# A change to a kernel

A Trainium2 kernel in Tile. Each change is traced through the code before it is run; then its result is given, and at the end why.

## The inputs

The reference program's inputs, by name, type and shape:

~~~text
x: float32 [2, 1024, 256]
ctx_1024: float32 [2, 77, 256]
mask_BxS2_bf1: bool [2, 77]
mask_Bx1x1xS2_ik0: int32 [2, 1, 1, 77]
L0_attn_Wq: float32 [256, 256]
L0_attn_Wk: float32 [256, 256]
L0_attn_Wv: float32 [256, 256]
L0_attn_Wo: float32 [256, 256]
L0_attn_W_down_kv: float32 [256, 64]
L0_attn_W_up_k: float32 [64, 256]
L0_attn_W_up_v: float32 [64, 256]
L0_xattn_Wq: float32 [256, 256]
L0_xattn_bq: float32 [256]
L0_xattn_Wk: float32 [256, 256]
L0_xattn_bk: float32 [256]
L0_xattn_Wv: float32 [256, 256]
L0_xattn_bv: float32 [256]
L0_xattn_Wo: float32 [256, 256]
L0_xattn_bo: float32 [256]
L0_ffn_w1: float32 [1024, 256]
L0_ffn_b1: float32 [1024]
L0_ffn_w2: float32 [256, 1024]
L0_ffn_b2: float32 [256]
L1_attn_Wq: float32 [256, 256]
L1_attn_bq: float32 [256]
L1_attn_Wk: float32 [256, 256]
L1_attn_bk: float32 [256]
L1_attn_Wv: float32 [256, 256]
L1_attn_bv: float32 [256]
L1_attn_Wo: float32 [256, 256]
L1_attn_bo: float32 [256]
L1_attn_random_matrix: float32 [16, 64]
L1_xattn_Wq: float32 [256, 256]
L1_xattn_bq: float32 [256]
L1_xattn_Wk: float32 [256, 256]
L1_xattn_bk: float32 [256]
L1_xattn_Wv: float32 [256, 256]
L1_xattn_bv: float32 [256]
L1_xattn_Wo: float32 [256, 256]
L1_xattn_bo: float32 [256]
L1_ffn_Wg: float32 [256, 8]
L1_ffn_bg: float32 [8]
L1_ffn_W1: float32 [8, 256, 1024]
L1_ffn_b1: float32 [8, 1024]
L1_ffn_W2: float32 [8, 1024, 256]
L1_ffn_b2: float32 [8, 256]
~~~

## The kernel

This version passes the check below. Parts that the changes do not touch are left out, as marked.

~~~python
from contextlib import ExitStack
import concourse.bass as bass
import concourse.tile as tile
from concourse import mybir
from concourse.masks import make_identity
from concourse._compat import with_exitstack
F32 = mybir.dt.float32
F32R = mybir.dt.float32r
BF16 = mybir.dt.bfloat16
U8 = mybir.dt.uint8
I32 = mybir.dt.int32
AF = mybir.ActivationFunctionType
# ... lines 13 to 15 left out
P = 128
B, S, D = 2, 1024, 256
H, HD = 16, 16
# ... lines 19 to 21 left out
NM = 64
KC = D // P
TPB = S // P
NT = B * TPB
BLK = 512
TPN = BLK // P
NBLK = S // BLK
NSLOT = 2 * NT + NE - 1
NG = 4
GP = 4
HA = HD + 1
VW = H * HA + 15
CLAMP = 10000.0
SAFE = 1000.0
MAGIC = 12582912.0
LN_EPS = 1e-5
C_BQ0, C_BK0, C_BQ1, C_BK1 = 0, 4, 8, 12
C_ABQ, C_ABK = 16, 18
C_B1 = 20
C_SEL = C_B1 + NE * (FF // P)
C_ROW = C_SEL + 1
C_HEAD = C_ROW + 1
NCOL = C_HEAD + 8
R_BV0, R_BO0, R_FB1, R_FB2 = 0, 256, 512, 1536
R_ABV, R_ABO, R_BV1, R_BO1, R_BG = 1792, 2048, 2304, 2560, 2816
NROW = 2824
@with_exitstack
def decoder_kernel(ctx: ExitStack, tc: tile.TileContext, a: dict, out: bass.AP):
    nc = tc.nc
    const = ctx.enter_context(tc.tile_pool(name="const", bufs=1))
    xpool = ctx.enter_context(tc.tile_pool(name="x", bufs=1))
    small = ctx.enter_context(tc.tile_pool(name="small", bufs=4))
    act = ctx.enter_context(tc.tile_pool(name="act", bufs=2))
    dram = ctx.enter_context(tc.tile_pool(name="dram", bufs=1, space=bass.MemoryType.DRAM))
    xn_rows = dram.tile([NT * P, D], F32, tag="xn_rows", name="xn_rows")
    def big():
        return ps_big.tile([P, 2, 512], F32, tag="big", name="big")
    def mm():
        return ps_mm.tile([P, 512], F32, tag="mm", name="mm")
    def tp():
        return ps_tp.tile([P, 512], F32, tag="tp", name="tp")
    xs = [xpool.tile([P, D], F32, tag=f"x{t}", name=f"x{t}") for t in range(NT)]
# ... lines 64 to 75 stand in the diff
        return (
            load_w(pool, f"x{l}_wq", NG * P),
            load_w(pool, f"x{l}_wk", NG * P),
            load_w(pool, f"x{l}_wv", D),
            load_w(pool, f"x{l}_wo", D),
        )
    ident = const.tile([P, P], F32, tag="ident", name="ident")
    make_identity(nc, ident)
    ident_h = const.tile([P, P], BF16, tag="ident_h", name="ident_h")
    nc.vector.tensor_copy(ident_h, ident)
    ones = const.tile([P, P], F32, tag="ones", name="ones")
    nc.gpsimd.memset(ones, 1.0)
    eps = const.tile([P, 1], F32, tag="eps", name="eps")
    nc.gpsimd.memset(eps, LN_EPS)
    def layernorm(b, put):
        mv = small.tile([P, TPB, 2], F32, tag="mv", name="mv")
        for i in range(TPB):
            st = small.tile([P, 6], F32, tag="st", name="st")
            nc.vector.bn_stats(st, xs[b * TPB + i])
            nc.vector.bn_aggr(mv[:, i, :], st)
        rstd = small.tile([P, TPB], F32, tag="rstd", name="rstd")
        nc.scalar.activation(rstd, mv[:, :, 1], AF.Sqrt, bias=eps)
        nc.vector.reciprocal(rstd, rstd)
        for i in range(TPB):
            xn = act.tile([P, D], F32, tag="xn", name="xn")
            nc.vector.tensor_scalar(
                xn, xs[b * TPB + i], mv[:, i, 0:1], rstd[:, i : i + 1], ALU.subtract, ALU.mult
            )
            put(i, xn)
    def layernorm_T(b, pool, tag):
        blocks = [pool.tile([P, KC, BLK], F32, tag=tag, name=tag) for _ in range(NBLK)]
        def put(i, xn):
# ... lines 108 to 110 left out
            n, j = divmod(i, TPN)
            nc.any.tensor_copy(
                blocks[n][:, :, j * P : (j + 1) * P],
                pt[:, : KC * P].rearrange("p (c t) -> p c t", c=KC),
            )
        layernorm(b, put)
        return blocks
    def add_row(t, off):
        nc.gpsimd.tensor_tensor(xs[t], xs[t], rows[:, off : off + D], ALU.add)
    def project_out(t, o, w):
        pt = tp()
        for c in range(KC):
            nc.tensor.transpose(pt[:, c * P : (c + 1) * P], o[:, c * P : (c + 1) * P], ident)
        oT = act.tile([P, KC, P], F32, tag="oT", name="oT")
        nc.any.tensor_copy(oT, pt[:, : KC * P].rearrange("p (c t) -> p c t", c=KC))
        pm = mm()
        for c in range(KC):
            nc.tensor.matmul(
                pm[:, :D], lhsT=oT[:, c, :], rhs=w[:, c, :], start=(c == 0), stop=(c == KC - 1)
            )
        nc.vector.tensor_tensor(xs[t], xs[t], pm[:, :D], ALU.add)
    def softmax_out(t, pv, w):
        pv3 = pv[:, : H * HA].rearrange("p (h e) -> p h e", e=HA)
        rden = small.tile([P, H, 1], F32, tag="rden", name="rden")
        nc.vector.reciprocal(rden, pv3[:, :, HD:HA])
        o = act.tile([P, H, HD], F32, tag="o", name="o")
        nc.vector.tensor_tensor(o, pv3[:, :, :HD], rden.to_broadcast([P, H, HD]), ALU.mult)
        project_out(t, o.rearrange("p h e -> p (h e)"), w)
    flag_t = const.tile([1, 1], I32, tag="flag_t", name="flag_t")
    with ExitStack() as ph:
# ... lines 141 to 154 stand in the diff
        wq = load_w(wp, "a0_wq", D)
        cols = const.tile([P, NCOL], F32, tag="cols", name="cols")
        nc.sync.dma_start(out=cols, in_=a["cols"])
        load_x(1)
        wo = load_w(wp, "a0_wo", D)
        e = wp.tile([P, 2, S], F32, tag="e", name="e")
        e_i = tw.tile([P, S], I32, tag="yf", name="e_i", bufs=1)
        nc.gpsimd.iota(e_i, pattern=[[1, S]], base=0, channel_multiplier=0)
        nc.vector.tensor_copy(e[:, 0, :], e_i)
        nc.scalar.activation(e[:, 1, :], e[:, 0, :], AF.Exp, scale=0.01 * 0.01)
        nc.scalar.activation(e[:, 0, :], e[:, 0, :], AF.Exp, scale=-0.01 * 0.01)
        QR, KR = 3, 2
# ... lines 167 to 194 stand in the diff
        for m in range(KC):
            for c in range(KC):
                nc.tensor.matmul(
                    pm[:, m * NM : (m + 1) * NM], lhsT=wkT[:, c, m * P : (m + 1) * P],
                    rhs=wd[:, c, :], start=(c == 0), stop=(c == KC - 1),
# ... lines 200 to 211 stand in the diff
                    ALU.subtract, ALU.mult,
                )
                pt = psum()
                for c in range(KC):
                    nc.tensor.transpose(
# ... lines 217 to 230 stand in the diff
            def qk(which, m, n):
                ns = slice(n * BLK, (n + 1) * BLK)
                pm = psum()
                if which:
                    nc.tensor.matmul(
                        pm, lhsT=wuk[:, m * P : (m + 1) * P], rhs=latT[:, ns],
                        start=True, stop=True,
                    )
# ... lines 239 to 245 stand in the diff
                nc.vector.scalar_tensor_tensor(
                    yf, pm.unsqueeze(1).to_broadcast([P, 2, BLK]), 1.0 if which else 1.0 / 16.0,
                    e[:, :, ns], ALU.mult, ALU.mult,
                )
                nc.vector.tensor_reduce(
                    amax[:, which, b * KC + m, n : n + 1], pm, AX.X, ALU.max,
                    apply_absolute_value=True,
                )
                yh = tw.tile([P, 2, BLK], F32R, tag="yh", name="yh")
                nc.scalar.copy(yh, yf)
                yl = tw.tile([P, 2, BLK], F32R, tag="yl", name="yl", bufs=1)
                nc.gpsimd.tensor_tensor(yl, yf, yh.bitcast(F32), ALU.subtract)
# ... lines 258 to 264 stand in the diff
            def vals(i):
                pm = psum()
                nc.tensor.matmul(
                    pm[:, :D], lhsT=latT[:, i * P : (i + 1) * P], rhs=wuv, start=True, stop=True
                )
                nc.scalar.copy(
# ... lines 271 to 284 stand in the diff
            src = kd[b][4 * g : 4 * g + 4].rearrange("(a s) r n v t -> s r a n v t", s=2)
            for s in range(2):
                nc.sync.dma_start(out=t[64 * s : 64 * s + RK].bitcast(F32), in_=src[s])
        units = [(b, g, n) for b in range(B) for g in range(NG) for n in range(NBLK)]
        def load_q(u):
            b, g, n = units[u]
# ... lines 291 to 302 stand in the diff
            if (qt, p, s, half) == (0, 0, 0, 0):
                tops[u] = small.tile([P, TPN, 4, 2], F32, tag="tops", name="tops", bufs=2)
            pm = ps_x.tile([P, 512], F32, tag="x", name="x")
            cut = min(max((n * TPN + qt + 1) * P - half * 512, 0), 512)
            for v, lo, hi in ((LOWER, 0, cut), (UPPER, cut, 512)):
                if hi > lo:
                    q, k = stacks(u, p, s, v)
                    nc.tensor.matmul(
                        pm[:, lo:hi], lhsT=q[:, qt * P : (qt + 1) * P],
                        rhs=k[:, half, lo:hi], start=True, stop=True,
                    )
            nc.vector.tensor_reduce(
                tops[u][:, qt, 2 * p + s, half : half + 1], pm, AX.X, ALU.max
            )
        def max_end(u):
            top = tops.pop(u)
            mx = small.tile([P, TPN, 4, 1], F32, tag="mx", name="mx")
            nc.vector.tensor_reduce(mx, top, AX.X, ALU.max)
            pm = ps_m.tile([P, 512], F32, tag="m", name="m")
            for qt in range(TPN):
# ... lines 323 to 336 stand in the diff
        def exp_job(u, step, j):
            b, g, n = units[u]
            p, s = divmod(j, 2)
            ps = ps_e.tile([P, 2, 512], F32, tag="e", name="e")
            psf = ps.rearrange("p a b -> p (a b)")
            pt = ptp.tile([P, 1024], F32, tag="pT", name="pT")
            if step < 2:
                v = (UPPER, LOWER)[n]
                q, k = stacks(u, p, s, v)
                for i in range(2):
                    kt = (1 - n) * TPN + 2 * step + i
                    nc.tensor.matmul(
                        ps[:, i, :], lhsT=k[:, kt // TPN, kt % TPN * P : (kt % TPN + 1) * P], rhs=q,
                        start=True, stop=True,
                    )
                nc.scalar.activation(pt, psf, AF.Exp)
            else:
                tt = step - 2
                kt = n * TPN + tt
                cut = (tt + 1) * P
                q, k = stacks(u, p, s, UPPER)
                nc.tensor.matmul(
                    ps[:, 0, 512 - cut :], lhsT=k[:, n, tt * P : cut], rhs=q[:, :cut],
                    start=True, stop=True,
                )
                q, k = stacks(u, p, s, LOWER)
                nc.tensor.matmul(
                    ps[:, 1, : 640 - cut], lhsT=k[:, n, tt * P : cut],
# ... lines 365 to 374 left out
                    out=d, in_=d, pattern=[[1, P]], compare_op=ALU.is_ge, fill=0.0, base=0,
                    channel_multiplier=-1,
                )
            pts[u, step, j] = pt
        pvs = {}
        def pv_job(u, step, i):
            b, g, n = units[u]
            if (step, i) == (0, 0):
                pvs[u] = ps_v.tile([P, 512], F32, tag="pv", name="pv")
            pv = pvs[u]
            if step < 2:
                kt = (1 - n) * TPN + 2 * step + i
                src, dst = slice(i * 512, (i + 1) * 512), slice(0, 512)
            else:
                tt = step - 2
                kt = n * TPN + tt
                cut = (tt + 1) * P
                src, dst = ((slice(0, cut), slice(0, cut)),
                            (slice(cut, 640), slice(cut - P, 512)))[i]
            for j in range(4):
                h = 4 * g + j
                nc.tensor.matmul(
                    pv[32 * j : 32 * j + 32, dst],
                    lhsT=vas[b][:, kt, h * HA : h * HA + 32],
                    rhs=pts[u, step, j][:, src],
                    start=(step == 0 and i == 0),
                    stop=(step == STEPS - 1 and i == 1),
                )
# ... lines 403 to 409 stand in the diff
            outs[u] = oT
        def norm_job(u):
            b, g, n = units[u]
            oT = outs.pop(u)
            pm = ps_m.tile([P, 512], F32, tag="m", name="m")
            for qt in range(TPN):
                nc.tensor.transpose(
# ... lines 417 to 426 stand in the diff
                rden.to_broadcast([P, TPN, 4, HD]),
                ALU.mult,
# ... lines 429 to 435 stand in the diff
            nc.scalar.copy(oT, pm[:, : KC * P].rearrange("p (c t) -> p c t", c=KC))
            for c in range(KC):
                nc.tensor.matmul(
                    pm[:, D : 2 * D], lhsT=oT[:, c, :], rhs=wo[:, c, :],
                    start=(c == 0), stop=(c == KC - 1),
                )
            t = b * TPB + i
            nc.vector.tensor_tensor(xs[t], xs[t], pm[:, D : 2 * D], ALU.add)
        def stats(b):
            mv = lp.tile([P, TPB, 2], F32, tag=f"mv{b}", name=f"mv{b}")
            for i in range(TPB):
                st = small.tile([P, 6], F32, tag="st", name="st")
                nc.vector.bn_stats(st, xs[b * TPB + i])
                nc.vector.bn_aggr(mv[:, i, :], st)
            rstd = lp.tile([P, TPB], F32, tag=f"rs{b}", name=f"rs{b}")
            nc.scalar.activation(rstd, mv[:, :, 1], AF.Sqrt, bias=eps)
            nc.vector.reciprocal(rstd, rstd)
            return mv, rstd
        turn = [0]
        def psum_first():
            turn[0] += 1
            if turn[0] % 3 == 0:
                return ps_m.tile([P, 512], F32, tag="m", name="m")
            return ps_x.tile([P, 512], F32, tag="x", name="x")
# ... lines 460 to 467 stand in the diff
        load_q(0)
        load_q(1)
        st1 = stats(1)
        for job in jobs[NFIRST:]:
            job()
        MAXES = [
            (qt, p, s, half)
            for qt in range(TPN) for p in range(2) for half in range(2) for s in range(2)
        ]
        todo = []
        def maxima(k):
            for _ in range(k):
                if todo:
                    job = todo.pop(0)
                    job()
        def add_maxima(u):
            if u < len(units):
                todo.extend(lambda m=m: max_job(u, *m) for m in MAXES)
                todo.append(lambda: max_end(u))
        for u in range(2):
            add_maxima(u)
        maxima(len(MAXES) + 1)
        LEAD = 8
        maxima(LEAD)
        late = []
        pend = []
        for u in range(len(units) + 1):
            if u < len(units):
                b, g, n = units[u]
                if u + 2 < len(units):
                    load_q(u + 2)
                if n == 0 and u + 2 < len(units):
# ... lines 500 to 514 stand in the diff
                         lambda u=u, step=step: pv_job(u, step, 1)]
# ... lines 516 to 527 stand in the diff
                while late:
                    late.pop(0)()
                norm_job(u - 1)
                for i in range(TPB):
                    proj_job(B - 1, i)
        am = small.tile([P, 2, B * KC, 1], F32, tag="am", name="am")
        nc.vector.tensor_reduce(am, amax, AX.X, ALU.max)
        nc.vector.tensor_tensor(am[:, 0], am[:, 0], am[:, 1], ALU.mult)
        pm = ps_m.tile([P, 512], F32, tag="m", name="m")
        for c in range(B * KC):
            nc.tensor.matmul(
                pm[:1, 8 * c : 8 * c + 8], lhsT=am[:, 0, c, :], rhs=cols[:, C_HEAD : C_HEAD + 8],
                start=True, stop=True,
            )
        top = small.tile([1, 1], F32, tag="gtop", name="gtop")
        nc.vector.tensor_reduce(top, pm[:1, : 8 * B * KC], AX.X, ALU.max)
        nc.vector.tensor_scalar(top, top, 16.0 * SAFE, None, ALU.is_le)
        nc.vector.tensor_scalar(top, top, -1.0, 1.0, ALU.mult, ALU.add)
        nc.vector.tensor_copy(flag_t, top)
    ps_big = ctx.enter_context(tc.tile_pool(name="ps_big", bufs=2, space=PSUM))
    ps_tp = ctx.enter_context(tc.tile_pool(name="ps_tp", bufs=2, space=PSUM))
    ps_mm = ctx.enter_context(tc.tile_pool(name="ps_mm", bufs=2, space=PSUM))
    const2 = ctx.enter_context(tc.tile_pool(name="const2", bufs=1))
    rows = const2.tile([P, NROW], F32, tag="rows", name="rows")
    nc.sync.dma_start(out=rows, in_=a["rows"].to_broadcast([P, NROW]))
    ctxT = load_w(const2, "ctxT", B * SK)
    mask0 = const2.tile([P, B * SK], U8, tag="mask0", name="mask0")
    nc.sync.dma_start(out=mask0, in_=a["mask0"].to_broadcast([P, B * SK]))
    mask1 = const2.tile([P, B * SK], I32, tag="mask1", name="mask1")
    nc.sync.dma_start(out=mask1, in_=a["mask1"].to_broadcast([P, B * SK]))
    wg = load_w(const2, "m_wg", NE)
    mb2 = load_w(const2, "m_b2", D, rows=NE)
    x0_ctx = ctx.enter_context(ExitStack())
    x0p = x0_ctx.enter_context(tc.tile_pool(name="x0p", bufs=1, side="right"))
    x_w = [load_xw(x0p, 0)]
    def general_attention():
        with ExitStack() as ph:
            wp = ph.enter_context(tc.tile_pool(name="a0w", bufs=1))
            for b in range(B):
                load_x(b)
            wk = load_w(wp, "a0_wk", D)
            wv = load_w(wp, "a0_wv", D)
            wd = load_w(wp, "a0_wd", NM)
            wuk = load_w(wp, "a0_wuk32", NG * P, rows=NM)
            wuv = load_w(wp, "a0_wuv", D, rows=NM)
            wq = load_w(wp, "a0_wq32", NG * P)
            wo = load_w(wp, "a0_wo", D)
            BAND = S + S - P
            band_i = wp.tile([P, BAND], I32, tag="band_i", name="band_i")
            nc.gpsimd.iota(band_i, pattern=[[1, BAND]], base=-(S - P), channel_multiplier=-1)
            band = wp.tile([P, BAND], F32, tag="band", name="band")
# ... lines 579 to 581 left out
            kvp = ph.enter_context(tc.tile_pool(name="a0kv", bufs=1))
            qp = ph.enter_context(tc.tile_pool(name="a0q", bufs=2))
            sp = ph.enter_context(tc.tile_pool(name="a0s", bufs=3))
            ptp = ph.enter_context(tc.tile_pool(name="a0pt", bufs=2))
# ... lines 586 to 589 left out
            def a0_scores(qz, kT, i, h):
                g, j = divmod(h, GP)
# ... lines 592 to 600 left out
                s = sp.tile([P, S], F32, tag="s", name="s")
# ... lines 602 to 605 left out
                off = S - P - i * P
                nc.vector.tensor_tensor_reduce(
                    out=s,
                    in0=s,
                    in1=band[:, off : off + S],
# ... lines 611 to 620 left out
            def a0_values(s, va, pv, h):
                pT = ptp.tile([P, TPB, P], F32, tag="pT", name="pT")
                for half in range(2):
# ... lines 624 to 629 left out
                    nc.scalar.copy(
# ... lines 631 to 642 left out
            for k in range(2):
                qz = kvp.tile([P, NG, GP, QT * P], F32, tag=f"qz{k}", name=f"qz{k}")
                nc.gpsimd.memset(qz, 0.0)
                qzs.append(qz)
            def a0_queries(xT, k):
                n, j = divmod(k * QT, TPN)
                for g in range(NG):
                    pm = mm()
                    for c in range(KC):
                        nc.tensor.matmul(
                            pm[:, : QT * P],
                            lhsT=wq[:, c, g * P : (g + 1) * P],
                            rhs=xT[n][:, c, j * P : (j + QT) * P],
# ... lines 656 to 658 left out
                    for jj in range(GP):
                        r = slice(32 * jj, 32 * jj + 32)
# ... lines 661 to 663 left out
            for b in range(B):
                xT = layernorm_T(b, qp, "xT")
                kT = kvp.tile([P, NG, S], F32, tag="kT", name="kT")
                va = kvp.tile([P, TPB, H, HA], F32, tag="va", name="va")
                nc.gpsimd.memset(va[:, :, :, HD:HA], 1.0)
                for n in range(NBLK):
                    kvT = kvp.tile([P, KC, BLK], F32, tag="kvT", name="kvT")
                    for m in range(KC):
                        pm = mm()
                        for w_i, w in enumerate((wk, wv)):
                            for c in range(KC):
                                nc.tensor.matmul(
                                    pm,
                                    lhsT=w[:, c, m * P : (m + 1) * P],
                                    rhs=xT[n][:, c, :],
# ... lines 679 to 682 left out
                    latT = qp.tile([NM, BLK], F32, tag="latT", name="latT")
                    pm = mm()
                    for c in range(KC):
                        nc.tensor.matmul(
                            pm[:NM, :], lhsT=wd[:, c, :], rhs=kvT[:, c, :],
                            start=(c == 0), stop=(c == KC - 1),
                        )
                    nc.any.tensor_copy(latT, pm[:NM, :])
                    for g in range(NG):
# ... lines 692 to 695 left out
                        nc.any.tensor_copy(kT[:, g, n * BLK : (n + 1) * BLK], pm)
                    for j in range(TPN):
# ... lines 698 to 702 left out
                        nc.any.tensor_copy(
                            va[:, n * TPN + j, :, :HD],
                            pm[:, :D].rearrange("p (h e) -> p h e", e=HD),
                        )
                a0_queries(xT, 0)
                ahead = []
                units = [(i, h) for i in range(TPB) for h in range(H)]
                LOOK = 2
                pv = None
                for u in range(len(units) + LOOK):
                    if u < len(units):
                        i, h = units[u]
                        k = i // QT
                        if h == 0 and i % QT == 0 and (k + 1) * QT < TPB:
                            a0_queries(xT, k + 1)
                        ahead.append(a0_scores(qzs[k % 2], kT, i, h))
                    if u >= LOOK:
# ... lines 720 to 725 left out
                        if h == H - 1:
                            pending.append((b * TPB + i, pv))
# ... lines 728 to 731 left out
    def xattn_prep(l, pool, mask_raw, neg):
# ... lines 733 to 745 left out
        for b in range(B):
            pm = mm()
            pm3 = pm[:, : NG * SK].rearrange("p (g k) -> p g k", k=SK)
            for g in range(NG):
# ... lines 750 to 757 left out
            kf = pool.tile([P, NG, SK], F32, tag="kf", name="kf")
            nc.vector.tensor_tensor(
                kf,
                pm3,
                cols[:, c_bk : c_bk + NG].unsqueeze(2).to_broadcast([P, NG, SK]),
                ALU.add,
            )
            nc.vector.tensor_tensor(
                kf, kf, m[:, b : b + 1, :].to_broadcast([P, NG, SK]), ALU.mult
            )
            nc.vector.tensor_tensor(
                kf, kf, mneg[:, b : b + 1, :].to_broadcast([P, NG, SK]), ALU.add
            )
            kb = pool.tile([P, NG, GP, SK], F32, tag=f"kb{b}", name=f"kb{b}")
# ... lines 772 to 776 left out
            keys.append(kb)
# ... lines 778 to 786 left out
            va = pool.tile([SK, H, HA], F32, tag=f"xva{b}", name=f"xva{b}")
            nc.gpsimd.memset(va[:, :, HD:HA], 1.0)
            nc.vector.tensor_tensor(
                va[:, :, :HD],
                pm[:SK, :D].rearrange("p (h e) -> p h e", e=HD),
                rows[:SK, r_bv : r_bv + D].rearrange("p (h e) -> p h e", e=HD),
                ALU.add,
            )
            vals.append(va)
        return keys, vals
    def xattn(l, mask_raw, neg):
        wq, _, _, wo = x_w[l]
        c_bq = (C_BQ0, C_BQ1)[l]
        r_bo = (R_BO0, R_BO1)[l]
        HH = H // 2
        with ExitStack() as ph:
            cp = ph.enter_context(tc.tile_pool(name=f"x{l}c", bufs=1))
            wk_p = ph.enter_context(tc.tile_pool(name=f"x{l}p", bufs=2))
            keys, vals = xattn_prep(l, cp, mask_raw, neg)
            pending = []
            def scores(qT, kb, j, half):
# ... lines 808 to 821 left out
                nc.vector.tensor_tensor(
                    s.rearrange("p (g j) k -> p g j k", j=GP),
                    ps4,
                    mx.to_broadcast([P, 2, GP, SK]),
# ... lines 826 to 850 left out
            for b in range(B):
                xT = layernorm_T(b, wk_p, "xT")
# ... lines 853 to 855 left out
                for n in range(NBLK):
                    qT = wk_p.tile([P, NG, BLK], F32, tag="xqT", name="xqT")
                    for g in range(NG):
                        pm = mm()
                        for c in range(KC):
                            nc.tensor.matmul(
                                pm, lhsT=wq[:, c, g * P : (g + 1) * P], rhs=xT[n][:, c, :],
# ... lines 863 to 868 left out
                    qTs.append(qT)
# ... lines 870 to 873 left out
                for u in range(len(units) + LOOK):
                    if u < len(units):
                        i, half = units[u]
                        ahead.append(scores(qTs[i // TPN], keys[b], i % TPN, half))
                    if u >= LOOK:
# ... lines 879 to 884 left out
                        if half == 1:
                            pending.append((b * TPB + i, pv))
                softmax_out(*pending.pop(0), wo)
    NFC = FF // P
    ff_ctx = ctx.enter_context(ExitStack())
    ffw = ff_ctx.enter_context(tc.tile_pool(name="ffw", bufs=1))
# ... lines 891 to 893 left out
    with tc.tile_pool(name="ffs", bufs=1) as fs:
        for name, rows_n, width, wqt in (("f_w1", D, FF, w1q), ("f_w2", FF, D, w2q)):
            w = load_w(fs, name, width, rows=rows_n)
# ... lines 897 to 905 left out
            wmean.append(mean)
# ... lines 907 to 915 left out
    def quantize(fq, src, amax, r, width, k):
# ... lines 917 to 921 left out
        nc.vector.tensor_scalar(src, src, r, sc, ALU.mult, ALU.mult)
        q = fq.tile([P, width], BF16, tag=f"q{k}", name=f"q{k}")
        nc.vector.tensor_scalar(q, src, MAGIC, MAGIC, ALU.add, ALU.subtract)
# ... lines 925 to 934 left out
    with tc.tile_pool(name="ffp", bufs=TPB + 1) as fp, tc.tile_pool(name="ffq", bufs=2) as fq:
        sq = fq.tile([P, FF], F32, tag="sq", name="sq", bufs=1)
        def rms(ssq, width, tag):
            r = small.tile([P, TPB], F32, tag=tag, name=tag)
            nc.scalar.activation(r, ssq, AF.Sqrt, bias=eps, scale=1.0 / width)
            nc.vector.reciprocal(r, r)
            return r
        def stats(src, width, ssq, amax, i):
            nc.scalar.activation(
                sq[:, :width], src, AF.Square, accum_out=ssq[:, i : i + 1]
            )
            nc.vector.tensor_reduce(
                amax[:, i : i + 1], src, AX.X, ALU.max, apply_absolute_value=True
            )
        for b in range(B):
# ... lines 950 to 952 left out
            def put(i, xn):
# ... lines 954 to 956 left out
                xns.append(xk)
# ... lines 958 to 963 left out
            for i in range(TPB):
# ... lines 965 to 977 left out
                nc.vector.scalar_tensor_tensor(
# ... lines 979 to 981 left out
                    rows[:, R_FB1 : R_FB1 + FF],
# ... lines 983 to 987 left out
                hs.append(h)
# ... lines 989 to 1003 left out
    w1_ctx = ctx.enter_context(ExitStack())
    w1p = w1_ctx.enter_context(tc.tile_pool(name="w1p", bufs=1, side="right"))
    la_w = [load_w(w1p, f"a1_w{n}", D) for n in "qkvo"]
    rm = load_w(w1p, "a1_rm", 8 * NM, rows=P)
    x_w.append(load_xw(w1p, 1))
    NPR = H // 2
    with ExitStack() as ph:
        kp_p = ph.enter_context(tc.tile_pool(name="a1k", bufs=1))
        lp = ph.enter_context(tc.tile_pool(name="a1p", bufs=2))
        wq, wk, wv, wo = la_w
        def features(dst, ps):
            psf = ps.rearrange("p a b -> p (a b)")
            e = lp.tile([P, 1024], F32, tag="e", name="e")
# ... lines 1017 to 1019 left out
        for b in range(B):
            xT = layernorm_T(b, lp, "xT")
            for i in range(TPB):
                add_row(b * TPB + i, R_ABO)
            kf = kp_p.tile([P, TPB, H * NM], F32, tag="kf", name="kf")
            va = kp_p.tile([P, TPB, H, HA], F32, tag="lva", name="lva")
            nc.gpsimd.memset(va[:, :, :, HD:HA], 1.0)
            qTs = []
            for n in range(NBLK):
                qkT = []
                for w, c_b, tag in ((wk, C_ABK, "lkT"), (wq, C_ABQ, "lqT")):
                    yT = lp.tile([P, KC, BLK], F32, tag=tag, name=tag)
                    for m in range(KC):
                        pm = mm()
                        for c in range(KC):
                            nc.tensor.matmul(
                                pm, lhsT=w[:, c, m * P : (m + 1) * P], rhs=xT[n][:, c, :],
# ... lines 1037 to 1041 left out
                    qkT.append(yT)
                kT, qT = qkT
                qTs.append(qT)
                for j in range(TPN):
                    i = n * TPN + j
                    pm = mm()
                    for c in range(KC):
                        nc.tensor.matmul(
                            pm[:, :D], lhsT=xT[n][:, c, j * P : (j + 1) * P], rhs=wv[:, c, :],
                            start=(c == 0), stop=(c == KC - 1),
                        )
                    nc.vector.tensor_tensor(
                        va[:, i, :, :HD],
                        pm[:, :D].rearrange("p (h e) -> p h e", e=HD),
                        rows[:, R_ABV : R_ABV + D].rearrange("p (h e) -> p h e", e=HD),
# ... lines 1057 to 1075 left out
            kv = lp.tile([P, NPR, 2, HA], F32, tag="kv", name="kv")
            nc.gpsimd.memset(kv, 0.0)
            pm4 = pm[:, : H * HA].rearrange("p (a h e) -> p a h e", h=2, e=HA)
            nc.vector.tensor_copy(kv[:NM, :, 0, :], pm4[:NM, :, 0, :])
            nc.vector.tensor_copy(kv[NM:, :, 1, :], pm4[NM:, :, 1, :])
            for n in range(NBLK):
                qf = kp_p.tile([P, NPR, BLK], F32, tag="qf", name="qf")
                for pp in range(NPR // 2):
                    ps = big()
                    for k in range(2):
                        m, col = divmod(2 * pp + k, NPR // 2)
# ... lines 1087 to 1096 left out
                for j in range(TPN):
# ... lines 1098 to 1106 left out
                    pm3 = pm[:, : H * HA].rearrange("p (h e) -> p h e", e=HA)
                    den = small.tile([P, H, 1], F32, tag="den", name="den")
                    nc.vector.tensor_scalar(den, pm3[:, :, HD:HA], 256.0e-6, None, ALU.max)
                    nc.vector.reciprocal(den, den)
                    o = act.tile([P, H, HD], F32, tag="o", name="o")
                    nc.vector.tensor_tensor(
                        o, pm3[:, :, :HD], den.to_broadcast([P, H, HD]), ALU.mult
                    )
                    project_out(b * TPB + n * TPN + j, o.rearrange("p h e -> p (h e)"), wo)
    mw = ctx.enter_context(tc.tile_pool(name="mw", bufs=1))
# ... lines 1117 to 1124 left out
    mw2_p = ctx.enter_context(tc.tile_pool(name="mw2", bufs=1))
# ... lines 1126 to 1131 left out
    mp = ctx.enter_context(tc.tile_pool(name="mp", bufs=2))
    rt_ctx = ctx.enter_context(ExitStack())
    rt = rt_ctx.enter_context(tc.tile_pool(name="rt", bufs=1))
    rt2 = rt_ctx.enter_context(tc.tile_pool(name="rt2", bufs=2))
# ... lines 1136 to 1155 left out
    def pick(g):
# ... lines 1157 to 1159 left out
        nc.vector.tensor_tensor(hot, g, best.to_broadcast(SH), ALU.is_equal)
        rank = rt2.tile(SH, F32, tag="rank", name="rank")
        nc.vector.tensor_scalar(rank, hot, -float(NE), None, ALU.mult)
        nc.vector.tensor_tensor(rank, rank, eidx.to_broadcast(SH), ALU.add)
        first = small.tile([P, NT, 1], F32, tag="first", name="first")
        nc.vector.tensor_reduce(first, rank, AX.X, ALU.min)
        nc.vector.tensor_tensor(hot, rank, first.to_broadcast(SH), ALU.is_equal)
        return best, hot
    g = rt.tile(SH, F32, tag="g", name="g")
    for b in range(B):
        def put(i, xn):
# ... lines 1171 to 1175 left out
            xT = act.tile([P, KC, P], F32, tag="oT", name="oT")
            nc.any.tensor_copy(xT, pt[:, : KC * P].rearrange("p (c t) -> p c t", c=KC))
            pm = mm()
            for c in range(KC):
                nc.tensor.matmul(
                    pm[:, :NE], lhsT=xT[:, c, :], rhs=wg[:, c, :],
                    start=(c == 0), stop=(c == KC - 1),
                )
            nc.vector.tensor_tensor(g[:, t, :], pm[:, :NE], rows[:, R_BG : R_BG + NE], ALU.add)
# ... lines 1185 to 1187 left out
    nc.vector.tensor_tensor(g, g, top.to_broadcast(SH), ALU.subtract)
# ... lines 1189 to 1191 left out
    nc.vector.tensor_tensor(g, g, top.to_broadcast(SH), ALU.mult)
# ... lines 1193 to 1198 left out
    pm = mm()
# ... lines 1200 to 1202 left out
    def running(src, n, pool, tag):
        k = 1
        while k < n:
            t = pool.tile(list(src.shape), F32, tag=tag, name=tag)
            nc.vector.tensor_copy(t[:, :k, :], src[:, :k, :])
            nc.vector.tensor_tensor(t[:, k:, :], src[:, k:, :], src[:, : n - k, :], ALU.add)
            src, k = t, 2 * k
        return src
# ... lines 1211 to 1219 left out
    nc.vector.tensor_tensor(
        full,
        cum[:, NT - 1, :].unsqueeze(2).to_broadcast([P, NE, NT]),
        jidx.to_broadcast([P, NE, NT]),
# ... lines 1224 to 1231 left out
    nc.vector.tensor_tensor(
        pos, pos, start.rearrange("p e o -> p o e").to_broadcast(SH), ALU.add
    )
    past = rt.tile([1, NSLOT, NE], F32, tag="past", name="past")
    nc.vector.tensor_tensor(
        past,
        csl[:1].rearrange("p e o -> p o e").to_broadcast([1, NSLOT, NE]),
        sidx[:1].rearrange("p o s -> p s o").to_broadcast([1, NSLOT, NE]),
# ... lines 1240 to 1253 left out
    for k, h in enumerate((h1, h2)):
        hp = rt2.tile(SH, F32, tag="hp", name="hp")
        nc.vector.tensor_tensor(hp, h, pos, ALU.mult)
        nc.vector.tensor_reduce(q_pos[:, k, :].unsqueeze(2), hp, AX.X, ALU.add)
# ... lines 1258 to 1271 left out
    pm = mm()
    SHR = [P, NT, P]
    SHS = [P, NT, NSLOT]
    for k, bk in enumerate((b1, b2)):
        ts = slice(k * NT, (k + 1) * NT)
        hot_r = rt.tile(SHR, F32, tag="hot_r", name="hot_r")
        nc.vector.tensor_tensor(
            hot_r, pidx.to_broadcast(SHR), q_row[:, ts, :].to_broadcast(SHR), ALU.is_equal
        )
        hot_s = rt.tile([P, NT, 3, NSLOT], F32, tag="hot_s", name="hot_s")
        nc.vector.tensor_tensor(
            hot_s[:, :, 0, :], sidx.to_broadcast(SHS), q_s[:, ts, :].to_broadcast(SHS),
            ALU.is_equal,
        )
        nc.vector.tensor_tensor(
            hot_s[:, :, 1, :], hot_s[:, :, 0, :], tok.unsqueeze(2).to_broadcast(SHS), ALU.mult
        )
        nc.vector.tensor_tensor(
            hot_s[:, :, 2, :], hot_s[:, :, 0, :], bk.to_broadcast(SHS), ALU.mult
# ... lines 1291 to 1309 left out
    nc.vector.tensor_tensor(gw, h1, b1.to_broadcast(SH), ALU.mult)
    nc.vector.tensor_tensor(h2, h2, b2.to_broadcast(SH), ALU.mult)
# ... lines 1312 to 1317 left out
        pm = mm()
# ... lines 1319 to 1322 left out
    sp = ctx.enter_context(tc.tile_pool(name="sp", bufs=2))
    xg_p = ctx.enter_context(tc.tile_pool(name="xg", bufs=4))
# ... lines 1325 to 1370 left out
        pm = mm()
# ... lines 1372 to 1401 left out
def kernel(**inputs):
# ... lines 1403 to 1407 left out
    def heads32(w):
        o = np.zeros(w.shape[:-1] + (H, 32), w.dtype)
        o[..., :HD] = w.reshape(w.shape[:-1] + (H, HD))
        return o.reshape(w.shape[:-1] + (H * 32,))
    def per_group(v, fill):
        o = heads32(v).reshape(H, 32).copy()
        o[:, HD] = fill
        return o.reshape(NG, P).T
# ... lines 1416 to 1433 left out
    rows = [
# ... lines 1435 to 1440 left out
    rm = np.zeros((8, HD, 8, NM), np.float32)
    for j in range(8):
        rm[j, :, j, :] = x["L1_attn_random_matrix"]
    ins = {
        "x": x["x"].reshape(B * S, D),
        "cols": np.concatenate(cols, axis=1),
        "rows": np.concatenate(rows)[None, :],
# ... lines 1448 to 1453 left out
        "a0_wkT": x["L0_attn_Wk"].T,
        "a0_wvT": x["L0_attn_Wv"].T,
# ... lines 1456 to 1463 left out
        "a1_rm": rm.reshape(P, 8 * NM),
# ... lines 1465 to 1484 left out
    out = nc.dram_tensor("out", (B * S, D), F32, kind="ExternalOutput").ap()
# ... lines 1486 to 1488 left out
    return r.results[0]["out"].reshape(B, S, D)
~~~

## The check

Each version is built for the chip and then run in the instruction-level simulator with its race detector on. The run must end, and the outputs must be finite and agree with the reference within bounds. A version can fail by a data race, a semaphore race, a deadlock, NaN or inf, wrong values, a read of memory that it has not written, or a refusal by the build. The simulator fills memory that was never written with NaN and refuses most reads of bytes that still belong to an earlier tile. Tile gives a tile its slot at its first write; tiles of one tag take their slots in the order in which the code first writes them, while other ready work may be reordered; a deadlock over slots is found when the kernel is built. The race detector takes semaphore waits and drains, with what follows from them, as order. Queue order serves between TensorE's matmuls and transposes, except in the row-tile case below; on another engine it does not order a compute instruction's write after an earlier compute instruction's read, whatever the distance. It also counts as data races, when nothing orders them, two engines on one PSUM bank and 32-partition quadrant, reads included; two matmuls from different row tiles of one tiling mode into one bank and quadrant; and two Pool instructions in which different Q7 cores both read or both write the same 16 partitions, the cores being counted from each operand's start partition. A wait on an engine's compute instruction covers its earlier compute instructions. Most reads of SBUF or PSUM bytes last written under another tensor's name are refused, padding included.

## Change 1, to the kernel above

~~~diff
--- before.py
+++ after.py
@@ -64,12 +64,13 @@
     def load_x(b):
         for t in range(b * TPB, (b + 1) * TPB):
             nc.sync.dma_start(out=xs[t], in_=a["x"][t * P : (t + 1) * P, :])
-    def load_w(pool, name, width, rows=D):
+    def load_w(pool, name, width, rows=D, tag=None):
+        tag = tag or name
         if rows <= P:
-            w = pool.tile([rows, width], F32, tag=name, name=name)
+            w = pool.tile([rows, width], F32, tag=tag, name=name)
             nc.sync.dma_start(out=w, in_=a[name])
         else:
-            w = pool.tile([P, rows // P, width], F32, tag=name, name=name)
+            w = pool.tile([P, rows // P, width], F32, tag=tag, name=name)
             nc.sync.dma_start(out=w, in_=a[name].rearrange("(c p) n -> p c n", p=P))
         return w
     def load_xw(pool, l):
@@ -141,14 +142,14 @@
         lp = ph.enter_context(tc.tile_pool(name="a0l", bufs=1))
         wp = ph.enter_context(tc.tile_pool(name="a0w", bufs=1))
         tw = ph.enter_context(tc.tile_pool(name="a0t", bufs=2))
-        ptp = ph.enter_context(tc.tile_pool(name="a0pt", bufs=8))
+        ptp = ph.enter_context(tc.tile_pool(name="a0pt", bufs=7))
         ps_e = ph.enter_context(tc.tile_pool(name="a0e", bufs=2, space=PSUM))
         ps_x = ph.enter_context(tc.tile_pool(name="a0x", bufs=2, space=PSUM))
         ps_v = ph.enter_context(tc.tile_pool(name="a0v", bufs=1, space=PSUM))
         ps_m = ph.enter_context(tc.tile_pool(name="a0m", bufs=1, space=PSUM))
         load_x(0)
-        wkT = load_w(wp, "a0_wkT", D)
-        wvT = load_w(wp, "a0_wvT", D)
+        wkT = load_w(tw, "a0_wkT", D, tag="yh")
+        wvT = load_w(tw, "a0_wvT", D, tag="yh")
         wd = load_w(wp, "a0_wd", NM)
         wuk = load_w(wp, "a0_wuk", D, rows=NM)
         wuv = load_w(wp, "a0_wuv", D, rows=NM)
@@ -167,28 +168,27 @@
         qst, kst = [], []
         for r in range(KR):
             t = lp.tile([P, 2, NBLK, 2, BLK], F32R, tag=f"kst{r}", name=f"kst{r}")
-            nc.gpsimd.tensor_copy(
+            nc.scalar.copy(
                 t.rearrange("p a n v t -> p (a n v t)"),
                 cols[:, C_ROW : C_ROW + 1].to_broadcast([P, 4 * S]),
             )
             kst.append(t)
         for r in range(QR):
-            t = lp.tile([P, 2, 2, BLK], F32R, tag=f"qst{r}", name=f"qst{r}")
+            t = lp.tile([P, 2, 2, 2, BLK], F32R, tag=f"qst{r}", name=f"qst{r}")
             nc.gpsimd.memset(t.bitcast(F32), 0.0)
             qst.append(t)
         RQ, RK = 3 * HD + 1, 3 * HD
-        qd, kd, vas, os_ = [], [], [], []
+        qd, kd, vas = [], [], []
         for b in range(B):
             qd.append(dram.tile([H, RQ, NBLK, 2, BLK], F32, tag=f"qd{b}", name=f"qd{b}"))
             kd.append(dram.tile([H, RK, NBLK, 2, BLK], F32, tag=f"kd{b}", name=f"kd{b}"))
             nc.sync.dma_start(
                 out=qd[b][:, RK].rearrange("h n v t -> h (n v) t"),
-                in_=qst[0][:H, 0, :1, :].bitcast(F32).to_broadcast([H, 2 * NBLK, BLK]),
+                in_=qst[0][:H, 0, 0, :1, :].bitcast(F32).to_broadcast([H, 2 * NBLK, BLK]),
             )
             va = lp.tile([P, TPB, VW], F32, tag=f"va{b}", name=f"va{b}")
             nc.gpsimd.memset(va, 1.0)
             vas.append(va)
-            os_.append(lp.tile([P, TPB, D], F32, tag=f"o{b}", name=f"o{b}"))
         nc.vector.tensor_tensor(wkT, wkT, wvT, ALU.add)
         wl = wp.tile([P, KC, NM], F32, tag="wl", name="wl")
         pm = ps_m.tile([P, 512], F32, tag="m", name="m")
@@ -200,12 +200,14 @@
                 )
         nc.scalar.copy(wl.rearrange("p c n -> p (c n)"), pm[:, : KC * NM])
         amax = lp.tile([P, 2, B * KC, NBLK], F32, tag="amax", name="amax")
-        def prep_jobs(b, mvr, psum):
-            xT = tw.tile([P, KC, S], F32, tag="xT", name="xT", bufs=1)
+        def prep_jobs(b, mvr, psum, queue):
+            xTs = {}
             latT = tw.tile([NM, S], F32, tag="latT", name="latT", bufs=1)
             mv, rstd = mvr
-            jobs = []
             def norm(i):
+                if i % TPN == 0:
+                    xTs[i // TPN] = tw.tile([P, KC, BLK], F32, tag="xT", name="xT", bufs=1)
+                xT = xTs[i // TPN]
                 xn = act.tile([P, D], F32, tag="xn", name="xn")
                 nc.vector.tensor_scalar(
                     xn, xs[b * TPB + i], mv[:, i, 0:1], rstd[:, i : i + 1],
@@ -217,14 +219,14 @@
                         pt[:, c * P : (c + 1) * P], xn[:, c * P : (c + 1) * P], ident
                     )
                 nc.scalar.copy(
-                    xT[:, :, i * P : (i + 1) * P],
+                    xT[:, :, i % TPN * P : (i % TPN + 1) * P],
                     pt[:, : KC * P].rearrange("p (c t) -> p c t", c=KC),
                 )
             def lat(n):
                 pm = psum()
                 for c in range(KC):
                     nc.tensor.matmul(
-                        pm[:NM, :], lhsT=wl[:, c, :], rhs=xT[:, c, n * BLK : (n + 1) * BLK],
+                        pm[:NM, :], lhsT=wl[:, c, :], rhs=xTs[n][:, c, :],
                         start=(c == 0), stop=(c == KC - 1),
                     )
                 nc.scalar.copy(latT[:, n * BLK : (n + 1) * BLK], pm[:NM, :])
@@ -239,7 +241,7 @@
                 else:
                     for c in range(KC):
                         nc.tensor.matmul(
-                            pm, lhsT=wq[:, c, m * P : (m + 1) * P], rhs=xT[:, c, ns],
+                            pm, lhsT=wq[:, c, m * P : (m + 1) * P], rhs=xTs[n][:, c, :],
                             start=(c == 0), stop=(c == KC - 1),
                         )
                 yf = tw.tile([P, 2, BLK], F32, tag="yf", name="yf", bufs=1)
@@ -258,7 +260,7 @@
                 dst = (qd, kd)[which][b]
                 parts = (yh, yl, yh) if which else (yh, yh, yl)
                 for r, y in enumerate(parts):
-                    nc.sync.dma_start(
+                    queue.dma_start(
                         out=dst[8 * m : 8 * m + 8, r * HD : (r + 1) * HD, n, :, :],
                         in_=y.bitcast(F32),
                     )
@@ -271,14 +273,12 @@
                     vas[b][:, i, : H * HA].rearrange("p (h e) -> p h e", e=HA)[:, :, :HD],
                     pm[:, :D].rearrange("p (h e) -> p h e", e=HD),
                 )
-            h = TPN
-            jobs += [lambda i=i: norm(i) for i in range(h)]
-            jobs += [lambda: lat(0), lambda: qk(1, 0, 0), lambda: qk(0, 0, 0)]
-            jobs += [lambda i=i: norm(i) for i in range(h, 2 * h)]
-            jobs += [lambda: lat(1), lambda: qk(1, 0, 1), lambda: qk(0, 0, 1)]
+            jobs = []
+            for n in range(NBLK):
+                jobs += [lambda i=i: norm(i) for i in range(n * TPN, (n + 1) * TPN)]
+                jobs += [lambda n=n: lat(n)]
+                jobs += [lambda n=n, m=m, w=w: qk(w, m, n) for m in range(KC) for w in (1, 0)]
             jobs += [lambda i=i: vals(i) for i in range(TPB)]
-            for n in range(NBLK):
-                jobs += [lambda n=n: qk(1, 1, n), lambda n=n: qk(0, 1, n)]
             return jobs
         def load_k(b, g):
             t = kst[(b * NG + g) % KR]
@@ -291,12 +291,11 @@
             t = qst[u % QR]
             src = qd[b][4 * g : 4 * g + 4, :, n].rearrange("(a s) r v t -> s r a v t", s=2)
             for s in range(2):
-                nc.sync.dma_start(out=t[64 * s : 64 * s + RQ].bitcast(F32), in_=src[s])
+                nc.sync.dma_start(out=t[64 * s : 64 * s + RQ, s].bitcast(F32), in_=src[s])
         LOWER, UPPER = (0, 1), (1, 0)
         def stacks(u, p, s, v):
             b, g, n = units[u]
-            r = slice(64 * s, 64 * s + 64)
-            return qst[u % QR][r, p, v[0], :], kst[(b * NG + g) % KR][r, p, :, v[1], :]
+            return qst[u % QR][:, s, p, v[0], :], kst[(b * NG + g) % KR][:, p, :, v[1], :]
         tops = {}
         def max_job(u, qt, p, s, half):
             b, g, n = units[u]
@@ -323,14 +322,14 @@
                 nc.tensor.transpose(
                     pm[:4, qt * P : (qt + 1) * P], mx[:, qt, :, 0], ident
                 )
-            mT = tw.tile([4, BLK], F32R, tag="mT", name="mT")
+            mT = tw.tile([4, BLK], F32R, tag="mT", name="mT", bufs=1)
             nc.vector.tensor_scalar(mT, pm[:4, :], -1.0, None, ALU.mult)
-            for p in range(2):
+            for j in range(4):
+                p, s = divmod(j, 2)
+                r = 64 * s + RK
                 nc.sync.dma_start(
-                    out=qst[u % QR][RK : RK + 65 : 64, p, :, :].bitcast(F32),
-                    in_=mT[2 * p : 2 * p + 2, :].bitcast(F32).unsqueeze(1).to_broadcast(
-                        [2, 2, BLK]
-                    ),
+                    out=qst[u % QR][r : r + 1, s, p, :, :].bitcast(F32),
+                    in_=mT[j : j + 1, :].bitcast(F32).unsqueeze(1).to_broadcast([1, 2, BLK]),
                 )
         pts = {}
         STEPS = 6
@@ -403,7 +402,7 @@
             if i == 1:
                 for j in range(4):
                     del pts[u, step, j]
-        outs = {}
+        outs, outq = {}, {}
         def evac_job(u):
             oT = tw.tile([P, BLK], F32, tag="oT", name="oT")
             nc.scalar.copy(oT, pvs.pop(u))
@@ -417,10 +416,12 @@
                     pm[:, qt * P : (qt + 1) * P], oT[:, qt * P : (qt + 1) * P], ident
                 )
             pm4 = pm.rearrange("p (q j e) -> p q j e", j=4, e=32)
+            if b not in outq:
+                outq[b] = lp.tile([P, TPB, D], F32, tag="oq", name="oq")
             rden = small.tile([P, TPN, 4, 1], F32, tag="rden", name="rden")
             nc.vector.reciprocal(rden, pm4[:, :, :, HD : HD + 1])
             nc.vector.tensor_tensor(
-                os_[b][:, n * TPN : (n + 1) * TPN, 64 * g : 64 * g + 64].rearrange(
+                outq[b][:, n * TPN : (n + 1) * TPN, 64 * g : 64 * g + 64].rearrange(
                     "p q (j d) -> p q j d", d=HD
                 ),
                 pm4[:, :, :, :HD],
@@ -429,7 +430,7 @@
             )
         def proj_job(b, i):
             pm = ps_m.tile([P, 512], F32, tag="m", name="m")
-            o = os_[b][:, i, :]
+            o = outq[b][:, i, :]
             for c in range(KC):
                 nc.tensor.transpose(pm[:, c * P : (c + 1) * P], o[:, c * P : (c + 1) * P], ident)
             oT = act.tile([P, KC, P], F32, tag="oT", name="oT")
@@ -460,8 +461,8 @@
         def psum_later():
             return ps_m.tile([P, 512], F32, tag="m", name="m")
         st0 = stats(0)
-        jobs = prep_jobs(0, st0, psum_first)
-        NFIRST = TPB + 6
+        jobs = prep_jobs(0, st0, psum_first, nc.sync)
+        NFIRST = TPB + 2 + 3 * KC + 1 + 1
         for job in jobs[:NFIRST]:
             job()
         load_k(0, 0)
@@ -500,15 +501,15 @@
                     load_k(*units[u + 2][:2])
                 add_maxima(u + 2)
                 if u == 0:
-                    late.extend(prep_jobs(1, st1, psum_later))
+                    late.extend(prep_jobs(1, st1, psum_later, nc.gpsimd))
                 for step in range(STEPS):
                     for j in range(4):
                         exp_job(u, step, j)
                         k = step * 4 + j
                         maxima((k + 1) * 33 // 24 - k * 33 // 24)
-                        if j % 2 and pend:
+                        if j in (1, 2) and pend:
                             pend.pop(0)()
-                        elif late and j % 2 == 0:
+                        elif late and j in (0, 3):
                             late.pop(0)()
                     pend.extend(
                         [lambda u=u, step=step: pv_job(u, step, 0),
@@ -516,12 +517,12 @@
                     )
                     if step == 1 and u:
                         late.insert(0, lambda u=u: norm_job(u - 1))
+                        if (g, n) == (0, 0):
+                            late.extend(lambda i=i: proj_job(b - 1, i) for i in range(TPB))
                 def last(u=u):
                     pv_job(u, STEPS - 1, 1)
                     evac_job(u)
                 pend[-1] = last
-                if (g, n) == (0, 0) and b:
-                    late.extend(lambda i=i: proj_job(b - 1, i) for i in range(TPB))
             else:
                 while pend:
                     pend.pop(0)()
~~~

### Trace

1. Inventory, in diff order.
   - `load_w` gains `tag=None`.
   - The `ptp` pool drops from 8 to 7 slots. `wkT` and `wvT` move from `wp` to `tw` under tag "yh".
   - The `kst` fill moves from Pool to ScalarE.
   - `qst` becomes `[P, 2, 2, 2, BLK]`, with s as an axis, and the zero-row source index follows. `os_` is removed.
   - `xT` becomes one `BLK` block per n in one slot. `prep_jobs` takes `queue`, its job list is reordered, and its y stores use `queue`.
   - `load_q` gains the s index, and `stacks` uses all 128 partitions.
   - `mT` has one slot and four row DMAs.
   - `outq` has one "oq" slot.
   - `NFIRST` changes, the second store queue is `nc.gpsimd`, the pops move to j in (1, 2) and (0, 3), and the proj jobs are queued earlier.

2. `wkT`/`wvT` in "yh". Each is `[P, 2, 256]` F32, 2 KiB, in a slot sized for yh at 4 KiB. `tw` is entered before `load_x(0)`, so the pool exists. The two DMAs take the two slots. Their last readers are `nc.vector.tensor_tensor(wkT, wkT, wvT, ALU.add)` and the `wl` matmuls. The first yh is written in `qk`, which needs latT and therefore wl. No reader of wkT is emitted after a yh, so the slots come free. `nc.scalar.copy(yh, yf)` writes all 1024 columns before any read, leaving no bytes of the older name.

3. Stacked operands. Does a K=128 product still equal the 64-row product? `nc.gpsimd.memset(t.bitcast(F32), 0.0)` clears all of qst. `load_q` writes only `t[64 * s : 64 * s + RQ, s]`, which is partitions 0..48 of s=0 and 64..112 of s=1. Slice s=0 therefore stays zero on partitions 49..127, and slice s=1 on 0..63 and 113..127. kst is first filled by `nc.scalar.copy` over `[P, 4096]`, matching 2·2·2·512, and `load_k` then covers 0..47 and 64..111. Every kst row is written, so if cols is finite the foreign half contributes 0. The source `src[s]` is [49, 2, 2, 512] and so is the destination. `stacks` gives q as [128, 512] and k as [128, 2, 512], which the unchanged slices fit. The ScalarE output is F32R, as the Pool copy's was.

4. Maximum rows. The old write put mT rows 2p and 2p+1 at partitions 48 and 112. The new one puts j=2p+s at r=64s+48 in slice `[s, p]`. For j=3, p=1 and s=1, giving partition 112. Both sides are [1, 2, 512]. Row RK is loaded with zeros by `load_q` from `qd[b][:, RK]`, whose source `qst[0][:H, 0, 0, :1, :]` is a zeroed [16, 1, 512] view. The one mT slot waits for its four DMAs, none of which needs a later mT.

5. xT blocks. For n=0 the jobs are norm 0..3, lat(0), then qk for m=0,1 with w=1,0; norm(4) follows. All readers of `xTs[0]` are emitted before `xTs[1]` is first written, so one slot suffices. Column `i % TPN * P` for i=7 is 384..512, inside BLK. The 18 jobs up to vals equal NFIRST = 8+2+6+2 = 18. Hence every store for b=0 precedes `load_k(0, 0)` and `load_q(0)`. The vals of b=0 are emitted before the loop, ahead of b=1's first latT write.

6. Seven pt slots. Can exp_job starve? Step k starts with 4 pts of step k-1 live. At j=0 there are 5 and at j=1 there are 6, then pv(k-1, 0) pops. j=2 makes 7, then pv(k-1, 1) pops and ends the four old tiles. j=3 reuses one of them. The peak is exactly 7, and the freeing matmuls are earlier in PE order than j=3's. At u=0, step 0, pend is empty and every pt is new. At a unit change step 0 pops the previous unit's step 5, `last` included, at j=2. In the last pass `while pend` drains. No cycle arises.

7. The "oq" slot. At u=8, step 1 inserts norm_job(7) at the front and appends proj_job(0, 0..7). Two late pops per step give norm(7) and proj 0 in step 2, two proj jobs in each of steps 3, 4 and 5, and proj 7 at u=9, j=0. norm_job(8), which creates `outq[1]`, is inserted after u=9's step 1. Every reader of `outq[0]` precedes the first write of `outq[1]`. The lambda reads `b` when called, and b is 1 through u=15, so b-1 is 0. evac_job(7) runs at u=8, step 0, before norm_job(7). The b=0 output gets g 0..3 and n 0..1 before any proj reads it.

8. Prep for b=1 on Pool's queue. There are 26 late jobs at 12 pops per unit, with a few norm_jobs, so they finish during u=2. `load_q(8)` and `load_k(1, 0)` are emitted at u=6, after the stores. The dtype is F32 on both sides, so nothing is cast. The Trainium skill's DMA page says same-queue DMAs are not ordered and that the completion semaphore is the order. qd and kd are pool tiles, so the load waits on the store through tracked dependencies, whichever queue issued it.

9. PSUM. The score matmuls no longer use two row tiles, so cross-row-tile pairs in a bank disappear there. pv's column tiles and the one ps_m slot keep their chains, since each job ends its own pm before the next.

10. Space. qst grows 24576 bytes. Savings are os_ 8192, pt 4096, wkT/wvT 4096, xT 4096 and mT 2048, a sum of 22528. Net growth is 2048 bytes. Printed total in this phase:
    - const: 512+256+512+32+384+32 = 1728
    - x: 16384
    - act: 6144
    - a0l: 32768+49152+18368+8192+256 = 108736
    - a0w: 15360
    - a0t: 8192 + 4·4096 (yf, yl, xT, latT) + 2048 + 4096 = 30720
    - a0pt: 28672
    - small, printed tags: about 2048

    The sum is 209792. The SBUF page of the Trainium skill gives about 208 KiB usable, 212992 bytes, leaving 3200. Tags of `small` and `act` in lines left out may take part of that, so the margin is thin but positive on the printed lines.

11. Weighing. No race, stale read or slot cycle was found. The riskiest new access is the full-partition product, closed by the memset of all of `qst` and the full `kst` copy. The seven pt slots are closed by the pop at j=2. The residual risk is a refusal for space. The forecast is a pass.

Verdict before the run: it passes the check (chance of passing: 77 in 100).

### Result

The version passed the check.

## Why change 1 passed

A near version deadlocked:

~~~text
DeadlockException: Deadlock detected!
Tile oq_3923 (needed by I-3926, InstTensorTensor from kernel.py::423) is waiting for a slot of tag 'oq' (without tag= or offset=, a tile's tag is its name) of pool 'a0l' (bufs=1); all of that tag's slots are held by oq_1153.
Tile m_3970 (needed by I-3971, InstMatmult from kernel.py::435) is waiting for a slot of tag 'm' (without tag= or offset=, a tile's tag is its name) of pool 'a0m' (bufs=1); all of that tag's slots are held by m_3918.
If the tiles on a line above must be live at the same time, raise bufs= for their tag or give some of them another tag.
  line 1487, in kernel: with tile_.TileContext(nc) as tc:
~~~

From that version to this one:

~~~diff
--- before.py
+++ after.py
@@ -518,10 +518,10 @@
                     if step == 1 and u:
                         late.insert(0, lambda u=u: norm_job(u - 1))
+                        if (g, n) == (0, 0):
+                            late.extend(lambda i=i: proj_job(b - 1, i) for i in range(TPB))
                 def last(u=u):
                     pv_job(u, STEPS - 1, 1)
                     evac_job(u)
                 pend[-1] = last
-                if (g, n) == (0, 0) and b:
-                    late.extend(lambda i=i: proj_job(b - 1, i) for i in range(TPB))
             else:
                 while pend:
~~~

The likeliest break was the single "oq" slot. `outq[b]` for both batches shares it, and `norm_job(8)`, the first norm job of b=1's units, writes the second tile. All eight `proj_job(0, i)` must be emitted before that write.

The line that ensures it is `late.extend(lambda i=i: proj_job(b - 1, i) for i in range(TPB))`, placed under `if step == 1 and u:` directly after `norm_job(u - 1)` is inserted. At u=8 the pops give norm_job(7) and proj 0 in step 2, proj 1 to 6 in steps 3 to 5, and proj 7 at u=9, j=0. `norm_job(8)` enters only after u=9's step 1.

The near version queued the eight jobs after u=8's last step. At u=9 only proj 0 to 3 run in steps 0 and 1; `late.insert(0, ...)` then puts `norm_job(8)` ahead of proj 4 to 7. Its InstTensorTensor needs oq_3923 while oq_1153 still has readers to come. Those readers need `ps_m`, held by m_3918, likely the `pm` of `norm_job(8)` itself; the InstMatmult on m_3970 is likely proj 4's transpose. The message shows both waits; the rule is the slot count in the code, with slots taken in emission order.

The trace in hindsight. The forecast was right. Step 7 decided it: it ran the `late` queue and found every reader of `outq[0]` ahead of the first write of `outq[1]`, which is what the near version breaks. Recounted: 18 jobs for `NFIRST`, 26 late jobs done during u=2, a peak of 7 pt tiles, 24576 bytes grown against 22528 saved, and a printed sum of 209792.

Step 10 rested partly on left-out lines, step 3 on a finite `cols`, and step 8 on Tile tracking the DRAM tiles. The pass settles space and the checker's view of the other two; it settles nothing about timing on the chip.

To carry over. When two per-batch tiles come to share one slot and their jobs run from a queue with front inserts, run the pops by hand and check that every reader of the old tile is emitted before the first write of the new one. Check also that the new tile's writer does not hold a PSUM slot which those readers need.
